# Finer interleaving in the cross-attention/FFN kernel: first-unit projection steps, attention score order, Gelu preload and the FFN output matmuls

A Trainium2 kernel in raw Bass, reviewed for correctness before it was run.

## The reference

~~~python
import numpy as np
import jax
import jax.numpy as jnp
def _softmax(x, axis=-1):
    return jax.nn.softmax(x, axis=axis)
def _gelu(x):
    return jax.nn.gelu(x, approximate=True)
def _silu(x):
    return jax.nn.silu(x)
def _sigmoid(x):
    return jax.nn.sigmoid(x)
def _layernorm(x, axis=-1, eps=1e-05):
    m = jnp.mean(x, axis=axis, keepdims=True)
    v = jnp.var(x, axis=axis, keepdims=True)
    return (x - m) / jnp.sqrt(v + eps)
def _scatter_add(tgt, idx, src, axis=0):
    return tgt.at[idx].add(src)
def _segment_sum(src, seg, n):
    return jax.ops.segment_sum(src, seg, n)
kernel_name = 'mk_xattn_ffn_d1_seqx_r8_01d8c2'
def setup_inputs(seed: int=0):
    np.random.seed(seed)
    _w = jnp.asarray
    def _rec_inputs():
        import jax
        import jax.numpy as jnp
        _rk = jax.random.key(seed)
        x = 0.0002417 + 0.9998 * jax.random.normal(jax.random.fold_in(_rk, 1), (1, 1024, 128), jnp.float32)
        _lenS = 1024 - jax.random.randint(jax.random.fold_in(_rk, 7), (1,), 0, max(1, 1024 // 4) + 1, jnp.int32)
        _lenS2 = 6404 - jax.random.randint(jax.random.fold_in(_rk, 8), (1,), 0, max(1, 6404 // 4) + 1, jnp.int32)
        _ctx_1024P = jax.random.normal(jax.random.fold_in(_rk, 11), (1, 16, 128), jnp.float32)
        _ctx_1024c = jax.random.dirichlet(jax.random.fold_in(_rk, 511), 0.3 * jnp.ones((16,), jnp.float32), (1, 6404))
        _ctx_1024t = jnp.einsum('bsk,bkd->bsd', _ctx_1024c, _ctx_1024P)
        _ctx_1024t = _ctx_1024t * jax.lax.rsqrt(jnp.mean(jnp.square(_ctx_1024t)) + 1e-12) * 0.953939
        ctx_1024 = 7.22013e-05 + 1.00017 * (_ctx_1024t + 0.3 * jax.random.normal(jax.random.fold_in(_rk, 611), (1, 6404, 128), jnp.float32))
        return (x, ctx_1024)
    x, ctx_1024 = _rec_inputs()
    def _L0_xattn_setup():
        import jax, jax.numpy as jnp
        import numpy as np
        D_MODEL = 128
        B, S = (4, 256)
        key = jax.random.key(seed)
        ks = jax.random.split(key, 10)
        s = 1.0 / np.sqrt(D_MODEL)
        return {'k': jax.random.normal(ks[0], (B, S, D_MODEL), jnp.float32), 'v': jax.random.normal(ks[1], (B, S, D_MODEL), jnp.float32), 'q': jax.random.normal(ks[2], (B, S, D_MODEL), jnp.float32), 'Wk': jax.random.normal(ks[3], (D_MODEL, D_MODEL), jnp.float32) * s, 'Wv': jax.random.normal(ks[4], (D_MODEL, D_MODEL), jnp.float32) * s, 'bv': jnp.zeros((D_MODEL,), jnp.float32), 'Wq': jax.random.normal(ks[5], (D_MODEL, D_MODEL), jnp.float32) * s, 'bq': jnp.zeros((D_MODEL,), jnp.float32), 'Wo': jax.random.normal(ks[6], (D_MODEL, D_MODEL), jnp.float32) * s, 'bo': jnp.zeros((D_MODEL,), jnp.float32)}
    _L0_xattn_all = _L0_xattn_setup()
    _L0_xattn_in = {k: v for k, v in _L0_xattn_all.items() if k in ('Wk', 'Wv', 'bv', 'Wq', 'bq', 'Wo', 'bo')}
    del _L0_xattn_all
    def _L0_ffn_setup():
        import jax, jax.numpy as jnp
        import numpy as np
        DIM = 128
        DEPTH = 2
        HEADS = 8
        DIM_HEAD = 64
        WINDOW = 64
        INNER = HEADS * DIM_HEAD
        HID = int(DIM * 4 * 2 / 3)
        B, N = (2, 1024)
        QK_SCALE = 8.0
        def shift_token(t):
            t1, t2 = jnp.split(t, 2, axis=-1)
            t2 = jnp.pad(t2, ((0, 0), (1, 0), (0, 0)))[:, :-1]
            return jnp.concatenate([t1, t2], axis=-1)
        def l2norm(t):
            return t / jnp.clip(jnp.linalg.norm(t, axis=-1, keepdims=True), 1e-12)
        def rotate_half(x):
            x1, x2 = jnp.split(x, 2, axis=-1)
            return jnp.concatenate([-x2, x1], axis=-1)
        def rotary_xpos(q, k):
            n = q.shape[-2]
            half_idx = jnp.arange(0, DIM_HEAD, 2, dtype=jnp.float32)
            inv_freq = 1.0 / 10000.0 ** (half_idx / DIM_HEAD)
            t = jnp.arange(n, dtype=jnp.float32)
            freqs = t[:, None] * inv_freq[None, :]
            freqs = jnp.concatenate([freqs, freqs], axis=-1)
            base = (half_idx + 0.4 * DIM_HEAD) / (1.4 * DIM_HEAD)
            power = (t - n // 2) / float(WINDOW // 2)
            scale = base[None, :] ** power[:, None]
            scale = jnp.concatenate([scale, scale], axis=-1)
            cos, sin = (jnp.cos(freqs), jnp.sin(freqs))
            q = q * cos * scale + rotate_half(q) * sin * scale
            k = k * cos / scale + rotate_half(k) * sin / scale
            return (q, k)
        def local_attention(q, k, v):
            b, h, n, d = q.shape
            w = n // WINDOW
            bq = q.reshape(b, h, w, WINDOW, d) * QK_SCALE
            bk = k.reshape(b, h, w, WINDOW, d)
            bv = v.reshape(b, h, w, WINDOW, d)
            def look_around(t):
                p = jnp.pad(t, ((0, 0), (0, 0), (1, 0), (0, 0), (0, 0)))
                return jnp.concatenate([p[:, :, :w], p[:, :, 1:]], axis=3)
            bk, bv = (look_around(bk), look_around(bv))
            bt = jnp.arange(n).reshape(w, WINDOW)
            btp = jnp.pad(bt, ((1, 0), (0, 0)), constant_values=-1)
            btk = jnp.concatenate([btp[:w], btp[1:]], axis=1)
            sim = jnp.einsum('bhwid,bhwjd->bhwij', bq, bk)
            i = bt[:, :, None]
            j = btk[:, None, :]
            mask = (i < j) | (i > j + WINDOW) | (j == -1)
            sim = jnp.where(mask, -jnp.finfo(sim.dtype).max, sim)
            attn = jax.nn.softmax(sim, axis=-1)
            out = jnp.einsum('bhwij,bhwjd->bhwid', attn, bv)
            return out.reshape(b, h, n, d)
        def _layer(x, wqkv, qs, ksc, wo, lg, lb, w1, b1, w2, b2):
            b, n, _ = x.shape
            h = shift_token(x)
            qkv = h @ wqkv
            q, k, v = jnp.split(qkv, 3, axis=-1)
            to_heads = lambda t: t.reshape(b, n, HEADS, DIM_HEAD).transpose(0, 2, 1, 3)
            q, k, v = (to_heads(q), to_heads(k), to_heads(v))
            q = l2norm(q) * qs
            k = l2norm(k) * ksc
            q, k = rotary_xpos(q, k)
            o = local_attention(q, k, v)
            o = o.transpose(0, 2, 1, 3).reshape(b, n, INNER)
            x = x + o @ wo
            h = shift_token(x)
            mu = h.mean(-1, keepdims=True)
            var = h.var(-1, keepdims=True)
            h = (h - mu) / jnp.sqrt(var + 1e-05) * lg + lb
            h = h @ w1 + b1
            a, g = jnp.split(h, 2, axis=-1)
            h = a * jax.nn.gelu(g, approximate=False)
            x = x + h @ w2 + b2
            return x
        key = jax.random.key(seed)
        ks = jax.random.split(key, 6)
        return {'x': jax.random.normal(ks[0], (B, N, DIM), jnp.float32), 'wqkv': jax.random.normal(ks[1], (DEPTH, DIM, 3 * INNER), jnp.float32) * 0.02, 'q_scale': jnp.ones((DEPTH, DIM_HEAD), jnp.float32), 'k_scale': jnp.ones((DEPTH, DIM_HEAD), jnp.float32), 'wo': jax.random.normal(ks[2], (DEPTH, INNER, DIM), jnp.float32) * 0.02, 'ln_g': jnp.ones((DEPTH, DIM), jnp.float32), 'ln_b': jnp.zeros((DEPTH, DIM), jnp.float32), 'w1': jax.random.normal(ks[3], (DEPTH, DIM, 2 * HID), jnp.float32) * 0.02, 'b1': jnp.zeros((DEPTH, 2 * HID), jnp.float32), 'w2': jax.random.normal(ks[4], (DEPTH, HID, DIM), jnp.float32) * 0.02, 'b2': jnp.zeros((DEPTH, DIM), jnp.float32)}
    _L0_ffn_all = _L0_ffn_setup()
    _L0_ffn_in = {k: v for k, v in _L0_ffn_all.items() if k in ('wqkv', 'q_scale', 'k_scale', 'wo', 'ln_g', 'ln_b', 'w1', 'b1', 'w2', 'b2')}
    del _L0_ffn_all
    return {'x': x, 'ctx_1024': ctx_1024, 'L0_xattn_Wk': _L0_xattn_in['Wk'], 'L0_xattn_Wv': _L0_xattn_in['Wv'], 'L0_xattn_bv': _L0_xattn_in['bv'], 'L0_xattn_Wq': _L0_xattn_in['Wq'], 'L0_xattn_bq': _L0_xattn_in['bq'], 'L0_xattn_Wo': _L0_xattn_in['Wo'], 'L0_xattn_bo': _L0_xattn_in['bo'], 'L0_ffn_wqkv': _L0_ffn_in['wqkv'], 'L0_ffn_q_scale': _L0_ffn_in['q_scale'], 'L0_ffn_k_scale': _L0_ffn_in['k_scale'], 'L0_ffn_wo': _L0_ffn_in['wo'], 'L0_ffn_ln_g': _L0_ffn_in['ln_g'], 'L0_ffn_ln_b': _L0_ffn_in['ln_b'], 'L0_ffn_w1': _L0_ffn_in['w1'], 'L0_ffn_b1': _L0_ffn_in['b1'], 'L0_ffn_w2': _L0_ffn_in['w2'], 'L0_ffn_b2': _L0_ffn_in['b2']}
def reference(x, ctx_1024, L0_xattn_Wk, L0_xattn_Wv, L0_xattn_bv, L0_xattn_Wq, L0_xattn_bq, L0_xattn_Wo, L0_xattn_bo, L0_ffn_wqkv, L0_ffn_q_scale, L0_ffn_k_scale, L0_ffn_wo, L0_ffn_ln_g, L0_ffn_ln_b, L0_ffn_w1, L0_ffn_b1, L0_ffn_w2, L0_ffn_b2):
    import jax
    import jax.numpy as jnp
    def _L0_xattn_ref(k, v, q, Wk, Wv, bv, Wq, bq, Wo, bo):
        import jax, jax.numpy as jnp
        import numpy as np
        D_MODEL = 128
        B, S = (4, 256)
        kp = jnp.einsum('bsd,ed->bse', k, Wk)
        vp = jnp.einsum('bsd,ed->bse', v, Wv) + bv
        qp = jnp.einsum('bsd,ed->bse', q, Wq) + bq
        scale = 1.0 / jnp.sqrt(jnp.float32(kp.shape[-1]))
        scores = jnp.einsum('bqd,bkd->bqk', qp, kp) * scale
        probs = jax.nn.softmax(scores, axis=-1)
        ctx = jnp.einsum('bqk,bkd->bqd', probs, vp)
        return jnp.einsum('bqd,ed->bqe', ctx, Wo) + bo
    def _L0_ffn_ref(x, wqkv, q_scale, k_scale, wo, ln_g, ln_b, w1, b1, w2, b2):
        import jax, jax.numpy as jnp
        import numpy as np
        DIM = 128
        DEPTH = 2
        HEADS = 8
        DIM_HEAD = 64
        WINDOW = 64
        INNER = HEADS * DIM_HEAD
        HID = int(DIM * 4 * 2 / 3)
        B, N = (2, 1024)
        QK_SCALE = 8.0
        def shift_token(t):
            t1, t2 = jnp.split(t, 2, axis=-1)
            t2 = jnp.pad(t2, ((0, 0), (1, 0), (0, 0)))[:, :-1]
            return jnp.concatenate([t1, t2], axis=-1)
        def l2norm(t):
            return t / jnp.clip(jnp.linalg.norm(t, axis=-1, keepdims=True), 1e-12)
        def rotate_half(x):
            x1, x2 = jnp.split(x, 2, axis=-1)
            return jnp.concatenate([-x2, x1], axis=-1)
        def rotary_xpos(q, k):
            n = q.shape[-2]
            half_idx = jnp.arange(0, DIM_HEAD, 2, dtype=jnp.float32)
            inv_freq = 1.0 / 10000.0 ** (half_idx / DIM_HEAD)
            t = jnp.arange(n, dtype=jnp.float32)
            freqs = t[:, None] * inv_freq[None, :]
            freqs = jnp.concatenate([freqs, freqs], axis=-1)
            base = (half_idx + 0.4 * DIM_HEAD) / (1.4 * DIM_HEAD)
            power = (t - n // 2) / float(WINDOW // 2)
            scale = base[None, :] ** power[:, None]
            scale = jnp.concatenate([scale, scale], axis=-1)
            cos, sin = (jnp.cos(freqs), jnp.sin(freqs))
            q = q * cos * scale + rotate_half(q) * sin * scale
            k = k * cos / scale + rotate_half(k) * sin / scale
            return (q, k)
        def local_attention(q, k, v):
            b, h, n, d = q.shape
            w = n // WINDOW
            bq = q.reshape(b, h, w, WINDOW, d) * QK_SCALE
            bk = k.reshape(b, h, w, WINDOW, d)
            bv = v.reshape(b, h, w, WINDOW, d)
            def look_around(t):
                p = jnp.pad(t, ((0, 0), (0, 0), (1, 0), (0, 0), (0, 0)))
                return jnp.concatenate([p[:, :, :w], p[:, :, 1:]], axis=3)
            bk, bv = (look_around(bk), look_around(bv))
            bt = jnp.arange(n).reshape(w, WINDOW)
            btp = jnp.pad(bt, ((1, 0), (0, 0)), constant_values=-1)
            btk = jnp.concatenate([btp[:w], btp[1:]], axis=1)
            sim = jnp.einsum('bhwid,bhwjd->bhwij', bq, bk)
            i = bt[:, :, None]
            j = btk[:, None, :]
            mask = (i < j) | (i > j + WINDOW) | (j == -1)
            sim = jnp.where(mask, -jnp.finfo(sim.dtype).max, sim)
            attn = jax.nn.softmax(sim, axis=-1)
            out = jnp.einsum('bhwij,bhwjd->bhwid', attn, bv)
            return out.reshape(b, h, n, d)
        def _layer(x, wqkv, qs, ksc, wo, lg, lb, w1, b1, w2, b2):
            b, n, _ = x.shape
            h = shift_token(x)
            qkv = h @ wqkv
            q, k, v = jnp.split(qkv, 3, axis=-1)
            to_heads = lambda t: t.reshape(b, n, HEADS, DIM_HEAD).transpose(0, 2, 1, 3)
            q, k, v = (to_heads(q), to_heads(k), to_heads(v))
            q = l2norm(q) * qs
            k = l2norm(k) * ksc
            q, k = rotary_xpos(q, k)
            o = local_attention(q, k, v)
            o = o.transpose(0, 2, 1, 3).reshape(b, n, INNER)
            x = x + o @ wo
            h = shift_token(x)
            mu = h.mean(-1, keepdims=True)
            var = h.var(-1, keepdims=True)
            h = (h - mu) / jnp.sqrt(var + 1e-05) * lg + lb
            h = h @ w1 + b1
            a, g = jnp.split(h, 2, axis=-1)
            h = a * jax.nn.gelu(g, approximate=False)
            x = x + h @ w2 + b2
            return x
        for l in range(DEPTH):
            x = _layer(x, wqkv[l], q_scale[l], k_scale[l], wo[l], ln_g[l], ln_b[l], w1[l], b1[l], w2[l], b2[l])
        return x
    x = x + _L0_xattn_ref(ctx_1024, ctx_1024, _layernorm(x, axis=-1), L0_xattn_Wk, L0_xattn_Wv, L0_xattn_bv, L0_xattn_Wq, L0_xattn_bq, L0_xattn_Wo, L0_xattn_bo)
    x = x + _L0_ffn_ref(_layernorm(x, axis=-1), L0_ffn_wqkv, L0_ffn_q_scale, L0_ffn_k_scale, L0_ffn_wo, L0_ffn_ln_g, L0_ffn_ln_b, L0_ffn_w1, L0_ffn_b1, L0_ffn_w2, L0_ffn_b2)
    return x
_drawn_inputs = setup_inputs
def setup_inputs(seed=0):
    import zlib
    import numpy as np
    out = dict(_drawn_inputs(seed))
    spreads = {'L0_xattn_bv': (0.0, 0.1),
     'L0_xattn_bq': (0.0, 0.343),
     'L0_xattn_bo': (0.0, 0.1),
     'L0_ffn_q_scale': (1.0, 0.6),
     'L0_ffn_k_scale': (1.0, 0.6),
     'L0_ffn_ln_g': (1.0, 0.6),
     'L0_ffn_ln_b': (0.0, 0.8),
     'L0_ffn_b1': (0.0, 0.8),
     'L0_ffn_b2': (0.0, 0.788)}
    factors = {'L0_ffn_w1': 6.893, 'L0_ffn_w2': 6.76}
    for name, (base, spread) in spreads.items():
        noise = np.random.default_rng([zlib.crc32(name.encode()), seed]).standard_normal(out[name].shape)
        drawn = base * np.exp(spread * noise) if base else spread * noise
        out[name] = jnp.asarray(drawn.astype(out[name].dtype))
    for name, factor in factors.items():
        out[name] = (out[name] * factor).astype(out[name].dtype)
    return out
~~~

## The kernel before

This version passed the check below.

Parts that the change does not touch are left out, as marked.

~~~python
from contextlib import ExitStack
import numpy as np
import concourse.bass as bass
from concourse import mybir
ALU = mybir.AluOpType
ACT = mybir.ActivationFunctionType
AX_X = mybir.AxisListType.X
F32 = mybir.dt.float32
F32R = mybir.dt.float32r
P = 128
MASKED = -1e30
class Shapes:
    def __init__(self, x, ctx, w1):
        _, self.n, self.d = x.shape
        _, self.keys, _ = ctx.shape
        self.tiles = self.n // P
        self.ktiles = self.keys // P
        self.tail = self.keys - self.ktiles * P
        self.hid = w1.shape[2] // 2
def shape_constants(n, heads_dim, window):
    half = np.arange(0, heads_dim, 2, dtype=np.float32)
    inv_freq = (1.0 / 10000.0 ** (half / np.float32(heads_dim))).astype(np.float32)
# ... lines 23 to 45 left out
def xattn_ffn_kernel(nc, x, ctx_1024, Wk, Wv, bv, Wq, bq, Wo, bo,
# ... lines 47 to 49 left out
    D = sh.d
    NT, KT, TAIL, NKEYS = sh.tiles, sh.ktiles, sh.tail, sh.keys
    DEPTH = wqkv.shape[0]
    INNER = wqkv.shape[2] // 3
    HD = q_scale.shape[1]
    H = INNER // HD
    HID = sh.hid
    WIN = HD
    SCALE = float(1.0 / np.sqrt(np.float32(D)))
    QK_SCALE = 8.0
    EPS = 1e-5
    PAIRS = NT // 2
    HALVES = 2
    UNITS = PAIRS * HALVES
    HK = KT // HALVES
    half0 = [h * HK * P for h in range(HALVES)]
    hkeys = [HK * P, HK * P + TAIL]
    CH = 4
    CB = HK * P // (2 * CH)
    chunks = [[(c * 2 * CB, CB, CB + (TAIL if h == HALVES - 1 and c == CH - 1 else 0)) for c in range(CH)]
              for h in range(HALVES)]
    G = 2
    NG = (HK + G) // G
    SC_STEP = {g: g for g in range(2 * CH)}
# ... lines 74 to 79 left out
    for u in range(UNITS):
        for g in range(NG):
            ring.append(("T", u, g))
            if u and g == 3:
                ring.append(("O", u - 1, 0))
    at = {e: i for i, e in enumerate(ring)}
    def merges_at(u):
        if u == UNITS - 1:
            return PAIRS - 1
        return u // HALVES - 1 if u and u % HALVES == 0 else None
    T_CT = 4
    N_CT = (KT + T_CT) // T_CT
    FIRST_CT = -(-hkeys[0] // (T_CT * P))
    exp_steps = {4: (0, 0), 6: (0, 1), 7: (0, 2), 8: (0, 3), 9: (1, 0), 11: (1, 1)}
    exp_late = {1: (1, 2), 3: (1, 3)}
    exps = [(0, j, c) for (j, c) in exp_steps.values()]
    for u in range(UNITS):
        for g in range(NG):
            if g in exp_late:
                exps.append((u, *exp_late[g]))
            if g in exp_steps and u + 1 < UNITS:
                exps.append((u + 1, *exp_steps[g]))
    exp_at = {e: i for i, e in enumerate(exps)}
    RING = 4
    N_UNITS = DEPTH * NT
    GT = 4
    NG_F = NT // GT
    NBLK = (HID + P - 1) // P
    VS = 4
    blk = [(b * P, min(P, HID - b * P)) for b in range(NBLK)]
    HID_PAD = blk[-1][1] // 32 * 32
    B2_ROW = -(-blk[-1][1] // 32) * 32
    assert B2_ROW < P
    with ExitStack() as ctx:
        def sem(name):
            return ctx.enter_context(nc.semaphore(name))
        def sb(name, shape, dt=F32, stack=ctx):
            return stack.enter_context(nc.sbuf_tensor(name, shape, dt))
        psum = ctx.enter_context(nc.psum_tensor("psum", [P, 8, 512], F32))
        x_sb = sb("x_sb", [P, NT, D])
        y_sb = [sb(f"y{l}", [P, NT, D]) for l in range(DEPTH)]
        mat = sb("mat", [P, 3, P])
        ident, down, edge = mat[:, 0, :], mat[:, 1, :], mat[:, 2, :]
        stats = sb("stats", [P, NT, 6])
        mv = sb("mv", [P, NT, 2])
        rstd = sb("rstd", [P, NT, 1])
        minus_half = sb("minus_half", [P, 2 * H])
        first = ExitStack()
        with first:
            a = lambda name, shape, dt=F32: sb(name, shape, dt, first)
            keyT = a("keyT", [P, 2, NKEYS], F32R)
            qh = a("qh", [P, 2, NT * P], F32R)
            qT = a("qT", [P, NT * P])
            w4 = a("w4", [P, 4, D])
            S0 = a("S0", [P, 2, hkeys[-1]])
            EARLY = 4 * (2 * NKEYS + 3 * NT * P + 4 * D + 2 * hkeys[-1])
            vals = a("vals", [P, 2, KT + 1, D], F32R)
            S1 = a("S1", [P, 2, hkeys[-1]])
            turned = a("turned", [P, RING, G, 2, 2 * P], F32R)
            LATE = EARLY + 4 * (2 * (KT + 1) * D + 2 * hkeys[-1] + RING * G * 4 * P)
            Sh = [S0, S1]
            pre = a("pre", [P, 2 * D + 1])
            woT, wqk, bqk = pre[:, 0:D], pre[:, D:2 * D], pre[:, 2 * D:2 * D + 1]
            wvo = a("wvo", [P, D])
            bqc = a("bqc", [P, 1])
            bvc = a("bvc", [P, 1])
            bvr = a("bvr", [P, P])
            bob = a("bob", [P, D])
            cmax = a("cmax", [P, UNITS, 2, CH])
            nmax = a("nmax", [P, UNITS, 2])
            zpart = a("zpart", [P, UNITS, 2, CH])
            accb = a("accb", [P, 2 * P])
            uT = a("uT", [P, 2 * P])
# ... lines 153 to 162 left out
        def f(name, shape, dt=F32):
            taken_bytes[0] += 4 * int(np.prod(shape[1:]))
            return sb(name, shape, dt, second)
        wqkv_sb = f("wqkv_sb", [P, DEPTH, 3 * INNER])
        rotl = f("rotl", [P, DEPTH, NT, 2, 2, HD])
        sc_b = f("sc_b", [P, 2, DEPTH, HD])
        mask = f("mask", [P, 2, WIN + P])
        mask_r = f("mask_r", [P, 2, WIN + P], F32R)
# ... lines 171 to 214 left out
        LOADS = 5
# ... lines 216 to 256 left out
        FFN_LOADS = 2 + DEPTH * (3 * NBLK + 2)
        G_LOADS = 3 * DEPTH
        @block.sync
        def _(sp):
# ... lines 261 to 279 left out
            sp.dma_start(mat[:, 1:3, :], mats[:, 1:3, :]).then_inc(ld_s, 16)
            sp.wait_ge(scores_ready, UNITS * 2 * CH)
            sp.dma_start(wqkv_sb[:, :, :], wqkv.rearrange("l p n -> p l n")).then_inc(ld_qkv, 16)
            for l in range(DEPTH):
                sp.dma_start(rotl[:, l, :, :, :, :],
                             rot_tab.rearrange("p t (c k d) -> p t c k d", c=2, k=2)).then_inc(ld_g, 16)
                for i, s in enumerate((q_scale, k_scale)):
                    sp.dma_start(sc_b[:, i, l, :], s[l:l + 1, :].broadcast_to([P, HD])).then_inc(ld_g, 16)
            sp.dma_start(mask[:, :, :], mask_tab).then_inc(ld_k, 16)
            sp.wait_ge(pv_done, UNITS * NG)
            sp.dma_start(wo_sb[:, :, :, :], wo.rearrange("l (c p) n -> p l c n", p=P)).then_inc(ld_wo, 16)
            sp.dma_start(wbsb[:, :, :], w1.rearrange("l p n -> p l n")).then_inc(ld_f, 16)
            for l in range(DEPTH):
                for b, (c0, w) in enumerate(blk):
                    if b == NBLK - 1:
                        sp.wait_ge(pads_set, 1)
                    sp.dma_start(w2_sb[0:w, l, b, :], w2[l, c0:c0 + w, :]).then_inc(ld_f, 16)
                    for k in range(2):
                        sp.dma_start(b1c[0:w, l, k, b:b + 1],
                                     b1[l, k * HID + c0:k * HID + c0 + w].rearrange("(p a) -> p a", a=1)).then_inc(ld_f, 16)
                sp.dma_start(lnc[:, 0, l:l + 1], ln_g[l, :].rearrange("(p a) -> p a", a=1)).then_inc(ld_f, 16)
                sp.dma_start(lnc[:, 1, l:l + 1], ln_b[l, :].rearrange("(p a) -> p a", a=1)).then_inc(ld_f, 16)
            sp.dma_start(w2_sb[B2_ROW:B2_ROW + 1, :, NBLK - 1, :], b2.rearrange("(a l) d -> a l d", a=1)).then_inc(ld_f, 16)
            for n in range(N_UNITS):
                sp.wait_ge(f_v_moved, n + 1)
                if n >= VS:
                    sp.wait_ge(a_o, 2 * (n - VS + 2))
                sp.dma_start(v_prev[:, n % VS, :], v_sb[WIN:2 * WIN, n % VS, :]).then_inc(f_vp[n % VS], 16)
            for g in range(NT // GT):
                sp.wait_ge(x_out, g + 1)
# ... lines 310 to 315 left out
        def cross_tensor(pe):
# ... lines 317 to 333 left out
            def query(b):
                pe.wait_ge(x_moved, b + 1)
                pe.wait_ge(pre_act, 2)
                pe.matmul(psum[:, b, :], wqk, qT[:, b * 512:(b + 1) * 512], start=True, stop=True).then_inc(q_made, 1)
            pe.wait_ge(ld_m, 16)
            turn_context(0)
# ... lines 340 to 342 left out
            pe.matmul(psum[:, 0, D:2 * D], w4[:, 0, :], w4[:, 1, :], start=True, stop=True)
            pe.matmul(psum[:, 0, 2 * D:2 * D + 1], w4[:, 1, :], bqc[:, :], start=True, stop=True).then_inc(pre_pe, 1)
            turn_x(0)
            pe.wait_ge(pre_act, 1)
            pe.wait_ge(bvr_ready, 1)
            pe.matmul(psum[:, 1, 0:D], w4[:, 2, :], woT, start=True, stop=True)
            pe.matmul(psum[:, 1, D:2 * D], bvr[:, :], woT, start=True, stop=True).then_inc(pre_pe, 1)
            turn_context(1)
            query(0)
# ... lines 352 to 386 left out
            def weigh(u, g):
# ... lines 388 to 392 left out
                slot = (u * NG + g) % RING
                for s, (c0, rows, t) in enumerate(group(h, g)):
                    if u < HALVES:
                        pe.wait_ge(vl_ready, t // piece + 1)
                    start, stop = g == 0 and s == 0, g == NG - 1 and s == len(group(h, g)) - 1
                    pe.matmul(psum[:, 6, :], vals[0:rows, 0, t, :],
                              turned[0:rows, slot, s, :, :].rearrange("p a b -> p (a b)"), start=start, stop=stop)
                    m = pe.matmul(psum[:, 7, 0:256], vals[0:rows, 1, t, :], turned[0:rows, slot, s, 0, :],
                                  start=start, stop=stop)
                m.then_inc(pv_done, 1)
            def output(u):
                b = enter(("O", u, 0))
                pe.wait_ge(acc_read, u + 1)
                for j in range(2):
                    m = pe.matmul(b[:, j * P:(j + 1) * P], uT[:, j * P:(j + 1) * P], wvo[:, :], start=True, stop=True)
                m.then_inc(ring_ready, 1)
            pe.wait_ge(q_low, 2)
            pe.wait_ge(ct_low, FIRST_CT)
            for k in range(2 * CH):
                scores(0, *divmod(k, CH))
                if FIRST_CT + k < N_CT:
                    turn_context(FIRST_CT + k)
            pe.wait_ge(ct_low, N_CT)
            for u in range(UNITS):
                for g in range(NG):
                    turn(u, g)
                    if u and g == 3:
                        output(u - 1)
                    if g in SC_STEP and u + 1 < UNITS:
                        scores(u + 1, *divmod(SC_STEP[g], CH))
                    if u == UNITS - 1:
                        if g == 2:
                            pe.wait_ge(scores_moved, UNITS * 2 * CH)
                            turn_y(pe, 0)
                        if g == 4:
                            project(pe, 0)
                        if g == 5:
                            turn_y(pe, 1)
                        if g == 8:
                            project(pe, 1)
                        if g == 12:
                            turn_qk(pe, 0)
                    if g >= 2:
                        weigh(u, g - 2)
                weigh(u, NG - 2)
                weigh(u, NG - 1)
        def last_output(pe):
            pe.wait_ge(acc_read, UNITS)
            for j in range(2):
                m = pe.matmul(psum[:, 6, j * P:(j + 1) * P], uT[:, j * P:(j + 1) * P], wvo[:, :], start=True, stop=True)
            m.then_inc(last_made, 1)
        def place(n):
            return divmod(n, NT)
        def is_unit(n):
            return 0 <= n < N_UNITS
        def group_from(n, lag):
            m = n - lag
            return m // GT - 1 if m > 0 and m % GT == 0 and m // GT - 1 < DEPTH * NG_F else None
        LAST_STEP = N_UNITS + 3
        front = []
        for n in range(-2, LAST_STEP):
            feed = group_from(n, 2) is not None
            if feed:
                front.append(("w2", group_from(n, 2)))
            if is_unit(n + 2):
                front.append(("yT", n + 2))
            if is_unit(n + 2) and not feed:
                front += [(kind, n + 2) for kind in ("q", "k", "v")]
            if is_unit(n + 1):
                front += [(kind, n + 1) for kind in ("qT", "kT")]
# ... lines 463 to 466 left out
            if group_from(n, 0) is not None:
                front.append(("shift", group_from(n, 0)))
        fat = {e: i for i, e in enumerate(front)}
        taken = {"yT": f_hT, "q": f_q_moved, "k": f_k_moved, "v": f_v_moved, "qT": f_qT_moved, "kT": f_kT_moved,
                 "w2": m_y, "hn": m_h2T, "shift": m_h2}
# ... lines 472 to 479 left out
        def turn_y(pe, n):
            l, t = place(n)
            if l == 0:
                pe.wait_ge(y0_ready, t // 2 + 1)
            else:
                pe.wait_ge(m_y, (l - 1) * NG_F + t // GT + 1)
            b = enter_front(pe, "yT", n)
            pe.transpose(b[:, 0:P], y_sb[l][:, t, :], ident).then_inc(f_yT, 1)
        def project(pe, n):
# ... lines 489 to 491 left out
            pe.wait_ge(f_hT, n + 1)
            h = hT[l][:, WIN + t * P:WIN + (t + 1) * P]
            for i, (kind, made) in enumerate((("q", f_q), ("k", f_k), ("v", f_v))):
                b = enter_front(pe, kind, n)
                pe.matmul(b[:, 0:INNER], h, wqkv_sb[:, l, i * INNER:(i + 1) * INNER], start=True, stop=True)\
                  .then_inc(made, 1)
        def turn_qk(pe, n):
            pe.wait_ge(f_rsum, n + 1)
            b = enter_front(pe, "qT", n)
            for a_ in range(H // 2):
                m = pe.transpose(b[:, a_ * P:(a_ + 1) * P],
                                 ra[:, n % 2, 0, 2 * a_:2 * a_ + 2, :].rearrange("p h d -> p (h d)"), ident)
            m.then_inc(f_qT, 1)
            pe.wait_ge(f_kn, n + 1)
            b = enter_front(pe, "kT", n)
            for a_ in range(H // 2):
                m = pe.transpose(b[:, a_ * P:(a_ + 1) * P],
                                 kn[:, 2 * a_:2 * a_ + 2, :].rearrange("p h d -> p (h d)"), ident)
            m.then_inc(f_kT, 1)
        def moved_b(i):
            return sum(k // 2 % NT > 0 for k in range(i + 1))
        def att_scores(pe, n, hg):
            l, t = place(n)
            pe.wait_ge(f_qT_moved, n + 1)
            pe.wait_ge(f_kT_moved, n + 1)
            if n == 0 and hg == 0:
                pe.wait_ge(const_ready, 2)
                pe.wait_ge(ends_set, 1)
            if n:
                pe.wait_ge(a_tA, 2 * (n - 1) + hg + 1)
                if moved_b(2 * (n - 1) + hg):
                    pe.wait_ge(a_tB, moved_b(2 * (n - 1) + hg))
            for b in range(2):
                rows = slice(b * HD, (b + 1) * HD)
                sc = psum[:, 2 + 2 * hg + b, :]
                pe.matmul(sc[:, 0:2 * (WIN + P)].rearrange("p (h k) -> p h k", h=2), ident_r[:, :],
                          mask_r[:, min(t, 1), :].unsqueeze(1).broadcast_to([P, 2, WIN + P]), start=True, stop=False)
                for e in range(2):
                    pr = 2 * hg + e
                    m = pe.matmul(sc[:, e * (WIN + P):(e + 1) * (WIN + P)], qTh[rows, n % 2, pr, :],
                                  kTh[rows, pr, t * P:t * P + WIN + P], start=False, stop=(e == 1))
            m.then_inc(a_s, 1)
        def att_turn(pe, n, hg):
            l, t = place(n)
            pe.wait_ge(a_p, 2 * n + hg + 1)
            for e in range(H // 2):
                m = pe.transpose(psum[:, 2 + 2 * hg, e * P:(e + 1) * P], prob[:, hg, e, WIN:WIN + P], ident)
            m.then_inc(a_t, 1)
            if t:
                for e in range(H // 2):
                    m = pe.transpose(psum[0:WIN, 3 + 2 * hg, e * WIN:(e + 1) * WIN], prob[0:WIN, hg, e, 0:WIN],
                                     ident[0:WIN, 0:WIN])
                m.then_inc(a_tb, 1)
        def att_weigh(pe, n, hg):
            l, t = place(n)
            i = 2 * n + hg
            pe.wait_ge(a_tA, i + 1)
            pe.wait_ge(f_v_moved, n + 1)
            if t:
                pe.wait_ge(a_tB, moved_b(i))
                pe.wait_ge(f_vp[(n - 1) % VS], 16 * ((n - 1) // VS + 1))
            if hg == 0 and n:
                pe.wait_ge(a_on, n)
            elif hg == 0:
                pe.wait_ge(accb_ready, UNITS)
            for e in range(H // 2):
                hd = hg * (H // 2) + e
                m = pe.matmul(psum[:, 7, hd * HD:(hd + 1) * HD], ptA[:, hg, e, :],
                              v_sb[:, n % VS, hd * HD:(hd + 1) * HD], start=True, stop=not t, skip_group_check=True)
                if t:
                    m = pe.matmul(psum[0:WIN, 7, hd * HD:(hd + 1) * HD], ptB[:, hg, e, :],
                                  v_prev[:, (n - 1) % VS, hd * HD:(hd + 1) * HD], start=False, stop=True,
                                  skip_group_check=True)
            m.then_inc(a_o, 1)
        def turn_o(pe, n):
            pe.wait_ge(a_on, n + 1)
            if n:
                pe.wait_ge(a_y1, n)
            else:
                pe.wait_ge(last_read, 1)
            for a_ in range(INNER // P):
# ... lines 573 to 575 left out
        def out_proj(pe, n):
# ... lines 577 to 583 left out
            m.then_inc(a_wo, 1)
        wborder = [(kind, b) for b in range(NBLK) for kind in (1, 0)]
        def shift(pe, k):
            l, g = divmod(k, NG_F)
# ... lines 588 to 590 left out
            pe.wait_ge(a_y1, (k + 1) * GT)
            bank = enter_front(pe, "shift", k)
            for s in range(GT):
                t = g * GT + s
                o = bank[:, s * HD:(s + 1) * HD]
                m = pe.matmul(o, down, y1[l][:, t, HD:D], start=True, stop=(t == 0), skip_group_check=True)
                if t:
                    m = pe.matmul(o, edge, y1[l][:, t - 1, HD:D], start=False, stop=True, skip_group_check=True)
            m.then_inc(m_sh, 1)
        def turn_hn(pe, k):
            pe.wait_ge(m_hn, k + 1)
            bank = enter_front(pe, "hn", k)
            for s in range(GT):
                m = pe.transpose(bank[:, s * P:(s + 1) * P], hn[:, s, :], ident)
            m.then_inc(m_hT, 1)
        def hidden(pe, k):
            l = k // NG_F
            pe.wait_ge(m_h2T, k + 1)
            done = min((k + 1) * GT + 2, N_UNITS)
            pe.wait_ge(a_on, done)
            pe.wait_ge(a_y1, min(done, (k + 1) * GT + 1))
            for i, (kind, b) in enumerate(wborder):
                if i >= 2:
                    pe.wait_ge(m_gelu if kind else m_mid, k * NBLK + b)
                c0, w = blk[b]
                pe.matmul(psum[0:w, 6 + i % 2, :], wbsb[:, l, kind * HID + c0:kind * HID + c0 + w],
                          h2T[:, :], start=True, stop=True).then_inc(m_w1, 1)
        def feed_out(pe, k):
            l = k // NG_F
            pe.wait_ge(m_mid, (k + 1) * NBLK)
            bank = enter_front(pe, "w2", k)
            for s in range(GT):
                o = bank[:, s * D:(s + 1) * D]
                for b, (c0, w) in enumerate(blk):
                    rows = w if b < NBLK - 1 else B2_ROW + 1
                    m = pe.matmul(o, mid[0:rows, b, s * P:(s + 1) * P], w2_sb[0:rows, l, b, :], start=(b == 0),
                                  stop=(b == NBLK - 1), skip_group_check=True)
            m.then_inc(m_w2, 1)
        @block.tensor
        def _(pe):
            cross_tensor(pe)
            for n in range(0, LAST_STEP):
                feed = group_from(n, 2) is not None
                if is_unit(n):
                    att_scores(pe, n, 0)
                if is_unit(n + 2) and not feed:
                    turn_y(pe, n + 2)
                if is_unit(n):
                    att_scores(pe, n, 1)
                if feed:
                    hidden(pe, group_from(n, 2))
                    feed_out(pe, group_from(n, 2))
                if n == 0:
                    last_output(pe)
                if is_unit(n - 1):
                    turn_o(pe, n - 1)
                if is_unit(n + 2) and not feed:
                    project(pe, n + 2)
                if is_unit(n):
                    att_turn(pe, n, 0)
                if is_unit(n + 2) and feed:
                    turn_y(pe, n + 2)
                if is_unit(n + 1):
                    turn_qk(pe, n + 1)
                if is_unit(n):
                    att_turn(pe, n, 1)
# ... lines 657 to 668 left out
        def _(act):
            def context_high(i):
                c0, w = 512 * i, min(512, NKEYS - 512 * i)
                act.wait_ge(ct_ready, i + 1)
                act.copy(keyT[:, 0, c0:c0 + w], psum[:, 4 + i % 4, 0:w]).then_inc(ct_high, 1)
            def move_x(b):
                act.wait_ge(x_turned, b + 1)
# ... lines 676 to 763 left out
            def probs(n, hg):
# ... lines 765 to 772 left out
                for e in range(H // 2):
                    hd = hg * (H // 2) + e
                    m = act.activation(prob[:, hg, e, :],
                                       psum[:, 2 + 2 * hg + e % 2, (e // 2) * (WIN + P):(e // 2 + 1) * (WIN + P)],
                                       ACT.Exp, bias=nb[:, n % 2, hd:hd + 1], scale=r8[:, n % 3, hd:hd + 1],
                                       accum_out=z[:, n % 2, hd:hd + 1])
# ... lines 779 to 781 left out
                act.wait_ge(a_t, i + 1)
                if i >= 2:
                    act.wait_ge(a_o, i - 1)
                act.copy(ptA[:, hg, :, :], psum[:, 2 + 2 * hg, :].rearrange("p (a t) -> p a t", t=P)).then_inc(a_tA, 1)
            def o_turned(n):
                act.wait_ge(a_oT, n + 1)
                if n:
                    act.wait_ge(a_wo, n)
                act.copy(oT[:, :, :], psum[:, 6, :].rearrange("p (a t) -> p a t", t=P)).then_inc(a_oTm, 1)
            def shifted(k):
                act.wait_ge(m_sh, k + 1)
                if k:
                    act.wait_ge(m_hn, k)
                act.copy(h2[:, :, HD:D], psum[:, front_bank("shift", k), 0:GT * HD].rearrange("p (s d) -> p s d", d=HD))\
                   .then_inc(m_h2, 1)
            def hn_turned(k):
                l = k // NG_F
                act.wait_ge(m_hT, k + 1)
                if k:
                    act.wait_ge(m_w1, 2 * NBLK * k)
                act.activation(h2T[:, :], psum[:, front_bank("hn", k), :], ACT.Identity, bias=lnc[:, 1, l:l + 1],
                               scale=lnc[:, 0, l:l + 1]).then_inc(m_h2T, 1)
            def gates(k):
                l = k // NG_F
                if k:
                    act.wait_ge(m_mid, k * NBLK)
                for b, (c0, w) in enumerate(blk):
                    act.wait_ge(m_w1, 2 * NBLK * k + 2 * b + 1)
                    act.activation(gl[0:w, b, :], psum[0:w, 6, :], ACT.Gelu,
                                   bias=b1c[0:w, l, 1, b:b + 1]).then_inc(m_gelu, 1)
            for j, c in exp_steps.values():
                expo(0, j, c)
            for u in range(UNITS):
                for g in range(NG):
                    high(u, g)
                    if g in exp_late:
                        expo(u, *exp_late[g])
                    if g in exp_steps and u + 1 < UNITS:
                        expo(u + 1, *exp_steps[g])
                    if g == 4 and merges_at(u) is not None:
                        alphas(merges_at(u))
                    if u == UNITS - 1:
                        if g == 4:
                            key_move(0)
                        if g == 5:
                            squares(0)
                        if g == 8:
                            key_move(1)
                        if g == 9:
                            squares(1)
                        if g == 12:
                            qk_turned(0)
                acc_b(u)
            for n in range(0, LAST_STEP):
                feed = group_from(n, 2) is not None
                if feed:
                    gates(group_from(n, 2))
                if is_unit(n):
                    probs(n, 0)
                if is_unit(n - 1):
                    o_turned(n - 1)
                if is_unit(n + 2) and not feed:
                    key_move(n + 2)
                if is_unit(n):
                    probs(n, 1)
                    turned_a(n, 0)
                if is_unit(n + 1):
                    qk_turned(n + 1)
                if is_unit(n):
                    turned_a(n, 1)
                if is_unit(n + 2) and feed:
                    key_move(n + 2)
                if group_from(n, 1) is not None:
# ... lines 855 to 860 left out
        def _(pool):
            pool.memset(minus_half[:, :], -0.5).then_inc(half_set, 1)
            pool.wait_ge(half_set, 1)
            def powers(i, tiles):
                pool.wait_ge(var_ready, i + 1)
                pool.tensor_tensor(rstd[:, tiles, 0], rstd[:, tiles, 0], minus_half[:, tiles], ALU.pow).then_inc(rstd_ready, 1)
            powers(0, norm_parts[0])
            powers(1, norm_parts[1])
            for i in range(LOADS):
                ts = slice(i * piece, (i + 1) * piece)
                pool.wait_ge(vh_ready, i + 1)
                pool.tensor_tensor(vals[:, 1, ts, :], raw[:, ts, :], vals[:, 0, ts, :].bitcast(F32), ALU.subtract)\
# ... lines 873 to 878 left out
            pool.tensor_copy(mask_r[:, :, :], mask[:, :, :]).then_inc(const_ready, 1)
            pool.tensor_copy(ident_r[:, :], ident).then_inc(const_ready, 1)
            pool.wait_ge(ld_g, 16 * G_LOADS)
            hh = HD // 2
# ... lines 883 to 891 left out
            def rotate(n):
# ... lines 893 to 895 left out
                if n >= 2:
                    pool.wait_ge(f_kn, n - 1)
                pool.tensor_tensor(rinv[:, n % 2, :], ss[:, :], minus_half[:, :], ALU.pow).then_inc(f_rinv, 1)
            def left_half(k):
                l, g = divmod(k, NG_F)
                pool.wait_ge(a_y1, (k + 1) * GT)
                if k:
                    pool.wait_ge(m_hn, k)
                pool.tensor_copy(h2[:, :, 0:HD], y1[l][:, g * GT:(g + 1) * GT, 0:HD]).then_inc(m_left, 1)
                pool.wait_ge(m_var, k + 1)
                pool.tensor_tensor(frs[:, :], fve[:, :], minus_half[:, 0:GT], ALU.pow).then_inc(m_rs, 1)
            for n in range(-2, LAST_STEP):
                if is_unit(n + 2):
# ... lines 909 to 914 left out
        def _(dve):
# ... lines 916 to 920 left out
            def channel_sums(ts):
                for t in ts:
                    m = dve.bn_stats(stats[:, t, :], x_sb[:, t, :])
                return m
            def norm_stats(i, sums=True):
                ts = range(NT)[norm_parts[i]]
                if sums:
# ... lines 928 to 966 left out
            def move_scores(u, j, c):
# ... lines 968 to 970 left out
                S = Sh[h]
# ... lines 972 to 1012 left out
            def move_output(u):
# ... lines 1014 to 1019 left out
                dve.tensor_copy(oh[:, u % HALVES, :, :],
                                psum[:, bank, 0:256].rearrange("p (j d) -> p j d", d=D)).then_inc(moved, 1)
                dve.wait_ge(moved, at["O", u, 0] + 1 if u < UNITS - 1 else 1)
            def merge_in(p):
                u0, u1 = HALVES * p, HALVES * p + 1
# ... lines 1025 to 1049 left out
            def h_turn(n):
# ... lines 1051 to 1053 left out
                dve.tensor_copy(hT[l][0:HD, c:c + P], psum[0:HD, front_bank("yT", n), 0:P])
                dve.tensor_copy(hT[l][HD:D, c + 1:c + 1 + P], psum[HD:D, front_bank("yT", n), 0:P]).then_inc(f_hT, 1)
            def query_move(n):
                dve.wait_ge(f_q, n + 1)
# ... lines 1058 to 1068 left out
            def rotate(n, k):
# ... lines 1070 to 1084 left out
                if k == 1:
                    m.then_inc(f_rab, 1)
            def square_sums(n):
                dve.wait_ge(f_sq, n + 1)
                if n:
# ... lines 1090 to 1097 left out
            def key_norm(n):
# ... lines 1099 to 1102 left out
                dve.tensor_tensor(kn[:, :, :], ra[:, n % 2, 1, :, :],
                                  rinv[:, n % 2, H:2 * H].unsqueeze(2).broadcast_to([P, H, HD]), ALU.mult).then_inc(f_kn, 1)
            def maxima(n, hg):
                i = 2 * n + hg
# ... lines 1107 to 1125 left out
            def o_norm(n):
# ... lines 1127 to 1131 left out
                dve.tensor_tensor(o_sb[:, :, :], psum[:, 7, :].rearrange("p (h d) -> p h d", h=H),
                                  rz[:, :].unsqueeze(2).broadcast_to([P, H, HD]), ALU.mult).then_inc(a_on, 1)
                dve.wait_ge(a_on, n + 1)
            def add_att(n):
# ... lines 1136 to 1159 left out
            def gated(k):
# ... lines 1161 to 1163 left out
                for b, (c0, w) in enumerate(blk):
                    dve.wait_ge(m_gelu, k * NBLK + b + 1)
                    dve.wait_ge(m_w1, 2 * NBLK * k + 2 * b + 2)
                    dve.scalar_tensor_tensor(mid[0:w, b, :], psum[0:w, 7, :],
                                             b1c[0:w, l, 0, b:b + 1], gl[0:w, b, :], ALU.add, ALU.mult).then_inc(m_mid, 1)
            def add_feed(k):
                l, g = divmod(k, NG_F)
# ... lines 1171 to 1184 left out
            for u in range(UNITS):
                for g in range(NG):
# ... lines 1187 to 1190 left out
                    if u and g == 3:
                        move_output(u - 1)
                        if merges_at(u) is not None:
                            merge_in(merges_at(u))
                    if merges_at(u) is not None and u < UNITS - 1:
                        if g == 8:
                            merge_weights(merges_at(u))
                        if g in (9, 10):
                            merge(merges_at(u), g - 9)
                    if g in SC_STEP and u + 1 < UNITS:
                        move_scores(u + 1, *divmod(SC_STEP[g], CH))
                    if u == UNITS - 2:
                        if g == 8:
                            link(channel_sums(range(0, 4)))
                        if g == 11:
                            link(channel_sums(range(4, NT - 2)))
                            norm_stats(2, sums=False)
                    if u == UNITS - 1:
                        if g == 0:
                            link(dve.memset(hT[0][:, 0:WIN + 1], 0.0))
                        if g == 1:
                            dve.memset(kTh[:, :, 0:WIN], 0.0).then_inc(ends_set, 1)
                        if g < PAIRS - 1:
                            normalise(2, (2 * g, 2 * g + 1)).then_inc(y0_ready, 1)
                        if g == 2:
                            h_turn(0)
                        if g == 4:
                            query_move(0)
                            value_move(0)
                        if g == 5:
                            h_turn(1)
                        if g == 6:
                            rotate(0, 0)
                        if g == 7:
                            rotate(0, 1)
                        if g == 8:
                            query_move(1)
                        if g == 9:
                            square_sums(0)
                        if g == 10:
                            value_move(1)
                            merge_weights(PAIRS - 1)
                        if g == 11:
                            rotate(1, 0)
                        if g == 12:
                            query_factor(0)
                            key_norm(0)
                            rotate(1, 1)
                            square_sums(1)
                acc_a(u)
            link(dve.memset(hT[1][:, 0:WIN + 1], 0.0))
            dve.memset(w2_sb[HID_PAD:P, :, NBLK - 1, :], 0.0).then_inc(pads_set, 1)
            link(dve.memset(mid[HID_PAD:P, NBLK - 1, :], 0.0))
            link(dve.memset(mid[B2_ROW:B2_ROW + 1, NBLK - 1, :], 1.0))
            for n in range(0, LAST_STEP):
                feed = group_from(n, 2) is not None
                if is_unit(n):
                    maxima(n, 0)
                if is_unit(n + 2) and not feed:
                    h_turn(n + 2)
                if is_unit(n):
                    maxima(n, 1)
                if feed:
# ... lines 1254 to 1294 left out
_INS = ['x', 'ctx_1024', 'L0_xattn_Wk', 'L0_xattn_Wv', 'L0_xattn_bv', 'L0_xattn_Wq', 'L0_xattn_bq', 'L0_xattn_Wo',
        'L0_xattn_bo', 'L0_ffn_wqkv', 'L0_ffn_q_scale', 'L0_ffn_k_scale', 'L0_ffn_wo', 'L0_ffn_ln_g', 'L0_ffn_ln_b',
        'L0_ffn_w1', 'L0_ffn_b1', 'L0_ffn_w2', 'L0_ffn_b2']
_OUTS = [((1, 1024, 128), 'float32')]
def kernel(**inputs):
# ... lines 1300 to 1308 left out
    for name, a in given.items():
        arrays[f"in_{name}_dram"] = a
        args.append(nc.dram_tensor(f"in_{name}_dram", a.shape, _mybir.dt.from_np(a.dtype), kind="ExternalInput").ap())
    for i, (shape, dtype) in enumerate(_OUTS):
        dt = _mybir.dt.from_np(_np.dtype(dtype))
        args.append(nc.dram_tensor(f"out_{i}_dram", shape, dt, kind="ExternalOutput").ap())
# ... lines 1315 to 1319 left out
~~~

## The change

The change shortens stalls on the tensor and scalar engines. Unit 1's projection and unit 0's query/key transposes move to later steps of the last cross-attention unit, and the score matmuls alternate between the two row halves of the array so that neighbours can overlap. A one-element Gelu into `warm` brings in the activation table before the hidden blocks are ready. `feed_out` now goes block by block, so the second FFN matmul starts without waiting for all three blocks of `mid` to be gated.

~~~diff
--- before.py
+++ after.py
@@ -123,8 +123,9 @@
         stats = sb("stats", [P, NT, 6])
         mv = sb("mv", [P, NT, 2])
         rstd = sb("rstd", [P, NT, 1])
         minus_half = sb("minus_half", [P, 2 * H])
+        warm = sb("warm", [1, 1])
         first = ExitStack()
         with first:
             a = lambda name, shape, dt=F32: sb(name, shape, dt, first)
             keyT = a("keyT", [P, 2, NKEYS], F32R)
@@ -427,15 +428,15 @@
                         if g == 4:
                             project(pe, 0)
                         if g == 5:
                             turn_y(pe, 1)
-                        if g == 8:
+                        if g == 9:
                             project(pe, 1)
-                        if g == 12:
-                            turn_qk(pe, 0)
                     if g >= 2:
                         weigh(u, g - 2)
                 weigh(u, NG - 2)
+                if u == UNITS - 1:
+                    turn_qk(pe, 0)
                 weigh(u, NG - 1)
         def last_output(pe):
             pe.wait_ge(acc_read, UNITS)
             for j in range(2):
@@ -521,15 +522,15 @@
                 pe.wait_ge(a_tA, 2 * (n - 1) + hg + 1)
                 if moved_b(2 * (n - 1) + hg):
                     pe.wait_ge(a_tB, moved_b(2 * (n - 1) + hg))
             for b in range(2):
-                rows = slice(b * HD, (b + 1) * HD)
-                sc = psum[:, 2 + 2 * hg + b, :]
-                pe.matmul(sc[:, 0:2 * (WIN + P)].rearrange("p (h k) -> p h k", h=2), ident_r[:, :],
+                pe.matmul(psum[:, 2 + 2 * hg + b, 0:2 * (WIN + P)].rearrange("p (h k) -> p h k", h=2), ident_r[:, :],
                           mask_r[:, min(t, 1), :].unsqueeze(1).broadcast_to([P, 2, WIN + P]), start=True, stop=False)
-                for e in range(2):
-                    pr = 2 * hg + e
-                    m = pe.matmul(sc[:, e * (WIN + P):(e + 1) * (WIN + P)], qTh[rows, n % 2, pr, :],
+            for e in range(2):
+                pr = 2 * hg + e
+                for b in range(2):
+                    rows = slice(b * HD, (b + 1) * HD)
+                    m = pe.matmul(psum[:, 2 + 2 * hg + b, e * (WIN + P):(e + 1) * (WIN + P)], qTh[rows, n % 2, pr, :],
                                   kTh[rows, pr, t * P:t * P + WIN + P], start=False, stop=(e == 1))
             m.then_inc(a_s, 1)
         def att_turn(pe, n, hg):
             l, t = place(n)
@@ -616,16 +617,15 @@
                 pe.matmul(psum[0:w, 6 + i % 2, :], wbsb[:, l, kind * HID + c0:kind * HID + c0 + w],
                           h2T[:, :], start=True, stop=True).then_inc(m_w1, 1)
         def feed_out(pe, k):
             l = k // NG_F
-            pe.wait_ge(m_mid, (k + 1) * NBLK)
             bank = enter_front(pe, "w2", k)
-            for s in range(GT):
-                o = bank[:, s * D:(s + 1) * D]
-                for b, (c0, w) in enumerate(blk):
-                    rows = w if b < NBLK - 1 else B2_ROW + 1
-                    m = pe.matmul(o, mid[0:rows, b, s * P:(s + 1) * P], w2_sb[0:rows, l, b, :], start=(b == 0),
-                                  stop=(b == NBLK - 1), skip_group_check=True)
+            for b, (c0, w) in enumerate(blk):
+                pe.wait_ge(m_mid, k * NBLK + b + 1)
+                rows = w if b < NBLK - 1 else B2_ROW + 1
+                for s in range(GT):
+                    m = pe.matmul(bank[:, s * D:(s + 1) * D], mid[0:rows, b, s * P:(s + 1) * P], w2_sb[0:rows, l, b, :],
+                                  start=(b == 0), stop=(b == NBLK - 1), skip_group_check=True)
             m.then_inc(m_w2, 1)
         @block.tensor
         def _(pe):
             cross_tensor(pe)
@@ -802,8 +802,9 @@
                 act.activation(h2T[:, :], psum[:, front_bank("hn", k), :], ACT.Identity, bias=lnc[:, 1, l:l + 1],
                                scale=lnc[:, 0, l:l + 1]).then_inc(m_h2T, 1)
             def gates(k):
                 l = k // NG_F
+                act.activation(warm[:, :], minus_half[0:1, 0:1], ACT.Gelu)
                 if k:
                     act.wait_ge(m_mid, k * NBLK)
                 for b, (c0, w) in enumerate(blk):
                     act.wait_ge(m_w1, 2 * NBLK * k + 2 * b + 1)
@@ -824,11 +825,11 @@
                         if g == 4:
                             key_move(0)
                         if g == 5:
                             squares(0)
-                        if g == 8:
+                        if g == 9:
                             key_move(1)
-                        if g == 9:
+                        if g == 10:
                             squares(1)
                         if g == 12:
                             qk_turned(0)
                 acc_b(u)
@@ -1223,11 +1224,11 @@
                             rotate(0, 0)
                         if g == 7:
                             rotate(0, 1)
                         if g == 8:
+                            square_sums(0)
+                        if g == 9:
                             query_move(1)
-                        if g == 9:
-                            square_sums(0)
                         if g == 10:
                             value_move(1)
                             merge_weights(PAIRS - 1)
                         if g == 11:
~~~

## The check

The check is the build for the chip, then a run in the instruction-level simulator with its race detector on. The run must end, and the outputs must be finite and agree with the reference within bounds. The ways it can end:

A. it passes
B. a data race: two accesses to the same memory (SBUF, PSUM or DRAM) that nothing orders, a PSUM bank conflict among them
C. a semaphore race: a wait that different increments can meet, or an increment or clear that is not ordered with a wait and can change what the wait sees
D. deadlock or hang: instructions wait on each other for ever, whether the build finds the cycle, the simulator stops, or the run times out
E. NaN or inf turns up in an output or on the way
F. wrong values: finite, but they differ from the reference by more than the check allows
G. a read of memory that was never written or still holds another tile's data, or an access out of bounds
H. the build refuses the kernel: no space, an operand or instruction that the hardware rules do not allow, or a check of the builder such as low-precision accumulation
I. the chip stops the program with an error

## The review, before the run

**Least trusted: `feed_out`.** HID = 341, so `blk` holds three blocks of 128, 128 and 85 rows. One PSUM bank holds four outputs of 128 fp32 columns, one per `s`.

The old nest finished all blocks of one `s` before the next `s` started. The new nest is `for b` outside and `for s` inside, still with `start=(b == 0)`. Four accumulation groups are now open at once in one bank, on the same partitions.

The Trainium skill's PSUM page says that a starting matmul clears the written-bits of the whole 2 KiB bank in the quadrants it writes, not only those of its own columns. Every output here covers 128 partitions, so all four quadrants are involved. Trace of one group `k`:

- b=0, s=0: clears the bank and sets bits on columns 0–127.
- b=0, s=1: clears the bank, including 0–127, and sets 128–255.
- b=0, s=2 and s=3: the same. Afterwards only 384–511 are set.
- b=1, s=0, 1, 2: `start=False` on clear bits, so each overwrites its b=0 partial sum and sets its bits.
- b=1, s=3: accumulates.
- b=2: all four accumulate.

Three of every four token tiles therefore lose hidden rows 0–127, six of the eight tiles in each layer. With `w2` scaled by 6.76, that is about a third of the variance of the FFN output, far above rounding. Layer 1 then mixes the damage onward through the shift and attention.

All values stay finite and every byte was written. `skip_group_check=True` removes the group check at this place. A correct form would start only at b=0, s=0, and let the other columns overwrite on clear bits.

**The new `m_mid` waits.** `gated` increments once per block in order, so `k * NBLK + b + 1` is exactly block b. `m_w2` still sits on the last matmul. Calling `enter_front` before the waits adds no cycle, because the bank's release does not depend on `m_mid`.

**`att_scores`.** Each bank gets one `start=True` mask matmul over 384 columns, then two accumulating matmuls. The interleaved groups lie in different banks, so neither clears the other. The last matmul issued still carries `a_s`. Safe.

**Front ring order.** NG = 13. The order of entries is still yT0, q0/k0/v0, yT1, q1/k1/v1, qT0, kT0, which matches `front`. Safe.

**Deadlock.**
- `project(pe, 1)`, `key_move(1)` and `query_move(1)` all sit at g=9, after that step's ring turn.
- `square_sums(0)` at g=8 needs `f_sq` from `squares(0)`, which ACT issues at g=5.
- `squares(1)` at g=10 follows `query_move(1)`, and `square_sums(1)` stays at g=12.
- `turn_qk(pe, 0)` needs `key_norm(0)`, which DVE issues at g=12 before `acc_a`.
- ACT's `qk_turned(0)` comes before `acc_b`, and PE issues `turn_qk` before the last `weigh`.

No cycle appears. `pv_done` still counts NG per unit.

**`warm`.** ACT does not wait on `half_set` itself. Pool does, before it raises `rstd_ready`, and the chain from there through DVE and PE reaches ACT long before `gates(0)`. Repeated writes of `warm` come from one in-order engine, with cross-engine waits between calls. Nothing reads it.

**Space.** The visible tensors come to about 205 KB per partition before the omitted ones, against roughly 208 KiB usable. `warm` adds four bytes plus padding. It lies below both overlaid stacks, so their relative sizes do not change.

**PSUM conflicts and NaN.** `enter_front` guards the same banks as before, and no new reader or writer appears. The remaining doubt is whether the simulator clears bits over the whole bank or only over the addressed columns.

Chances: A 0.09, B 0.02, C 0.01, D 0.03, E 0.01, F 0.81, G 0.01, H 0.02, I 0.00.

Forecast: F.

## The result

The version gave wrong values.

~~~text
output 0 (1, 1024, 128): relative error 5.997e-01 (under 2e-2 is asked for); farthest at (0, 761, 91): -0.30036336183547974 for 67.68473815917969
~~~

## The repair

A later version passed the same check. Against the failing version:

~~~diff
--- before.py
+++ after.py
@@ -613,22 +613,22 @@
             for i, (kind, b) in enumerate(wborder):
                 if i >= 2:
                     pe.wait_ge(m_gelu if kind else m_mid, k * NBLK + b)
                 c0, w = blk[b]
                 pe.matmul(psum[0:w, 6 + i % 2, :], wbsb[:, l, kind * HID + c0:kind * HID + c0 + w],
                           h2T[:, :], start=True, stop=True).then_inc(m_w1, 1)
         def feed_out(pe, k):
             l = k // NG_F
             bank = enter_front(pe, "w2", k)
-            for b, (c0, w) in enumerate(blk):
-                pe.wait_ge(m_mid, k * NBLK + b + 1)
-                rows = w if b < NBLK - 1 else B2_ROW + 1
-                for s in range(GT):
+            pe.wait_ge(m_mid, (k + 1) * NBLK)
+            for s in range(GT):
+                for b, (c0, w) in enumerate(blk):
+                    rows = w if b < NBLK - 1 else B2_ROW + 1
                     m = pe.matmul(bank[:, s * D:(s + 1) * D], mid[0:rows, b, s * P:(s + 1) * P], w2_sb[0:rows, l, b, :],
                                   start=(b == 0), stop=(b == NBLK - 1), skip_group_check=True)
             m.then_inc(m_w2, 1)
         @block.tensor
         def _(pe):
             cross_tensor(pe)
             for n in range(0, LAST_STEP):
                 feed = group_from(n, 2) is not None
                 if is_unit(n):
~~~

## Why

The fault is the loop order in `feed_out`, together with the start flag that the reordering left as it was:

`for b, (c0, w) in enumerate(blk):` outside, `for s in range(GT):` inside, and `start=(b == 0), stop=(b == NBLK - 1)`.

The four outputs `bank[:, s * D:(s + 1) * D]` share one PSUM bank and cover all 128 partitions. In the old order each `s` went through its three blocks before the next `s` began. In the new order four sums are open at once, and each of them opens with a starting matmul.

The Trainium skill's page "PSUM — Partial Sum Buffer" states that a starting matmul clears the written-bits of the whole 2 KiB bank in the quadrants it writes, while the data stays. It also states that a matmul without the flag adds where the bit is set and overwrites where it is clear. For one group `k`:

- At b=0 the starts for s=0, 1, 2 and 3 run one after another. Each clears the bits set by those before it. Only columns 384–511 (s=3) end with their bits set.
- At b=1 the outputs s=0, 1 and 2 find clear bits, so each replaces its b=0 partial sum and sets its bits. The output s=3 adds.
- At b=2 all four add.

Three of the four tiles in a group thus lose the product over hidden rows 0–127, which is 128 of the 341 rows of `w2`. The bias row in the last block survives. The loss is finite, and the run reported no race, so the message is one of values: `relative error 5.997e-01`.

The farthest point, `(0, 761, 91)`, fits. Token 761 lies in tile 5, since 5 · 128 = 640. That tile is s=1 of group 1, one of the outputs that lose their first block. A single point does not prove the pattern, because layer 1 also takes in damaged values from layer 0.

In the repair, the line that cures the fault is the exchanged nest, `for s in range(GT):` outside and `for b, (c0, w) in enumerate(blk):` inside. A later start still clears the bits of the earlier columns, but those sums are already complete. Nothing accumulates onto them again, and their data stays. This removes the cause. `skip_group_check=True` stands in the old, failing and repaired versions alike, so the repair does not silence a check.

The repair also replaces `pe.wait_ge(m_mid, k * NBLK + b + 1)` with `pe.wait_ge(m_mid, (k + 1) * NBLK)`. That suits the new order, in which the first `s` already reads all three blocks of `mid`. The old thresholds were exact: `gated` raises `m_mid` once per block in order, so they were not the source of the wrong values. The two edits were run only together, so this part rests on the count.

The repair leaves the rest of the change in place: the shifted steps around units 0 and 1, the alternating score matmuls in `att_scores`, the `warm` activation, and `enter_front` ahead of the `m_mid` wait in `feed_out`. The repaired version passed with them, so none of them causes the failure by itself. The interleaving in `att_scores` is harmless because its two groups lie in different banks, `psum[:, 2 + 2 * hg + b, ...]`.

Another correction would keep the block-by-block order with `start=(b == 0 and s == 0)`. The other columns would then find clear bits and overwrite at b=0. It is not run.

No run shows the contents of the bank or the error per tile. The relation between 5.997e-01 and the lost share cannot be fixed exactly, since the error measure is not defined in what is printed.

## On a chip

Yes, on trn2, with the start flags executed as written, the same partial sums would be lost without any error raised. This rests on the Trainium skill's PSUM page, which reports as measured that a second starting matmul in the same bank and quadrants makes the first group's next matmul overwrite its sum; this kernel was not run on a chip.

## The review in hindsight

The review named the cause and the right letter. The deciding step was to ask what the unchanged `start=(b == 0)` means once `for s` is the inner loop, and then to follow the written-bits column by column: "Afterwards only 384–511 are set" and "each overwrites its b=0 partial sum and sets its bits". Its count of three affected tiles in four agrees with the farthest error lying in tile 5, an s=1 output.

It separated this from `att_scores`, where groups are also interleaved but in different banks. The repaired version kept that part and passed.

One figure is loose: "about a third of the variance of the FFN output" does not say whether it is per damaged tile or over all tiles. On a damaged tile the lost rows are 128 of 341. The size of the error was far enough above the bound that this did not matter.

## What to carry to other kernels

When a change swaps the loops around accumulating matmuls, list the sums that are open at the same time in each PSUM bank and quadrant. If a second sum opens there with a start flag while the first is unfinished, the first loses what it has so far, even though their columns are disjoint. Check whether each sum can be finished before the next starts. If instead the first matmul alone is to carry the start flag, check that the sums use disjoint columns and that this matmul covers every quadrant the others write. Look hardest where `skip_group_check=True` is set, since a flag that was harmless in the old order stays in place in the new one.
